# A change to a kernel

A Trainium2 kernel in raw Bass. Each change is traced through the code before it is run; then its result is given, and at the end why.

## The inputs

From the reference program:

~~~python
kernel_name = 'mk_adaln_d2_jaxref_r8_f68f57'
~~~

The reference program's inputs, by name, type and shape:

~~~text
L0_attn_hidden_states: float32 [2, 1024, 128]
L0_attn_Wq: float32 [1024, 128]
L0_attn_Wk: float32 [256, 128]
L0_attn_Wv: float32 [256, 128]
L0_attn_Wo: float32 [128, 1024]
L0_ffn_gate_w: float32 [32, 128]
L0_ffn_w1: float32 [32, 128, 96]
L0_ffn_w3: float32 [32, 128, 96]
L0_ffn_w2: float32 [32, 96, 128]
L0_ffn_e_bias: float32 [32]
L0_c: float32 [2, 128]
L0_wmod: float32 [128, 768]
L1_attn_W_q: float32 [128, 128]
L1_attn_b_q: float32 [128]
L1_attn_W_k: float32 [128, 128]
L1_attn_b_k: float32 [128]
L1_attn_W_v: float32 [128, 128]
L1_attn_b_v: float32 [128]
L1_attn_W_o: float32 [128, 128]
L1_attn_b_o: float32 [128]
L1_ffn_ln1_w: float32 [128]
L1_ffn_ln2_w: float32 [128]
L1_ffn_Wq: float32 [128, 128]
L1_ffn_bq: float32 [128]
L1_ffn_Wk: float32 [128, 32]
L1_ffn_bk: float32 [32]
L1_ffn_Wv: float32 [128, 32]
L1_ffn_bv: float32 [32]
L1_ffn_qn_w: float32 [8]
L1_ffn_kn_w: float32 [8]
L1_ffn_Wg: float32 [8, 8]
L1_ffn_bg: float32 [8]
L1_ffn_Wo: float32 [128, 128]
L1_ffn_bo: float32 [128]
L1_ffn_Wr: float32 [128, 8]
L1_ffn_br: float32 [8]
L1_ffn_W1: float32 [8, 128, 512]
L1_ffn_b1: float32 [8, 512]
L1_ffn_W2: float32 [8, 256, 128]
L1_ffn_b2: float32 [8, 128]
L1_c: float32 [2, 128]
L1_wmod: float32 [128, 768]
~~~

## The kernel

This version passes the check below. Parts that the changes do not touch are left out, as marked.

~~~python
from contextlib import ExitStack
import numpy as np
import concourse.bass as bass
from concourse import mybir
F32 = mybir.dt.float32
F32R = mybir.dt.float32r
BF16 = mybir.dt.bfloat16
U32 = mybir.dt.uint32
ALU = mybir.AluOpType
ACT = mybir.ActivationFunctionType
AX = mybir.AxisListType.X
P = 128
B, S, D = 2, 1024, 128
# ... lines 14 to 16 left out
TPB = S // P
CPB = S // 512
NH, NKV = 16, 4
REP = NH // NKV
# ... lines 21 to 37 left out
def stage_load(nc, k, a):
    with ExitStack() as c:
        sem = lambda n: c.enter_context(nc.semaphore(n))
# ... lines 41 to 120 left out
def stage_ln(nc, k, name, dst, scale, shift, y=None, pre=None, tiles=None, rms=None):
# ... lines 122 to 136 left out
    with nc.Block() as block:
        if y is None:
            @block.sync
            def _(sp):
                sp.wait_ge(k.params_ld, 16 * k.n_params)
        @block.tensor
        def _(pe):
            def turn(ch):
# ... lines 145 to 149 left out
                ins.then_inc(turned, 1)
# ... lines 151 to 157 left out
            def use(ch):
                w = tiles[0]
                if y is not None and ch == 0:
                    pe.wait_ge(added, used.turns + NC)
# ... lines 162 to 167 left out
                for t in range(4 * ch, 4 * ch + 4):
                    if ch:
                        pe.wait_ge(tile_taken, used.tiles + t - 3)
                    nc.tensor.matmul(k.bank(t % 4)[:, 0:width], dst[:, t * P:(t + 1) * P], w,
                                     start=True, stop=True, skip_group_check=True).then_inc(tile_full, 1)
# ... lines 173 to 182 left out
        def _(dve):
# ... lines 184 to 188 left out
            def measure(ch):
                t4 = four(ch)
                if y is not None:
                    dve.wait_ge(turned, used.turns + ch + 1)
                    src = k.bank(ch).rearrange("p (t d) -> p t d", t=4)
                    nc.vector.tensor_tensor(k.x[:, t4, :], src, k.x[:, t4, :], ALU.add).then_inc(added, 1)
                    dve.wait_ge(added, used.turns + ch + 1)
# ... lines 196 to 211 left out
            def take(ch):
                if rms:
                    dve.wait_ge(r_std, ch + 1)
                    nc.vector.reciprocal(k.rms_r[:, four(ch)], k.rms_std[:, four(ch)]).then_inc(r_ready, 1)
                    dve.wait_ge(r_ready, ch + 1)
                for t in range(4 * ch, 4 * ch + 4):
                    dve.wait_ge(tile_full, used.tiles + t + 1)
                    tiles[2](dve, t, k.bank(t % 4)[:, 0:width]).then_inc(tile_taken, 1)
# ... lines 220 to 236 left out
        def _(act):
# ... lines 238 to 275 left out
            out(2)
            if rms:
                rms_deviation(1)
            centre(3)
            if rms:
                rms_deviation(2)
# ... lines 282 to 288 stand in the diff
    CT = P // REP
    UNITS = [(0, kt) for kt in range(4)] + [(1, kt) for kt in range(TPB)]
    NU = len(UNITS)
    STEPS = NU * G
    RING = 3
    LAG = 2
    SCORE_BANKS = 3
    U = 1 + REP // 2
    def unit_lo(n):
        qc, kt = UNITS[n % NU]
        return max(0, kt * P - qc * 512)
    def on_diagonal(n):
        qc, kt = UNITS[n % NU]
        return kt >= 4 * qc
    def closes(n):
        qc, kt = UNITS[n % NU]
        return kt == 4 * qc + 3
    def score_jobs(n):
        size = max(1, 512 // (512 - unit_lo(n)) // 2 * 2) if 512 - unit_lo(n) <= 256 else 1
        return [tuple(range(h, h + size)) for h in range(0, REP, size)]
    first_score = [0]
    diagonals = [0]
# ... lines 311 to 330 left out
    def spread_over(jobs, first, last):
        widths = [512 - unit_lo(n) for n in range(first, last)]
        weights = [3 if job[0] == "proj" else 1 for job in jobs]
        at, upto, done = first, widths[0], 0
        for job, weight in zip(jobs, weights):
# ... lines 336 to 338 left out
            plan.setdefault(at, []).append(job)
# ... lines 340 to 342 left out
    spread_over(woven(1), 4, NU)
    for g in range(2, G):
        spread_over([("turn", g - 1, 1, 0)] + woven(g), NU * (g - 1), NU * g)
    plan.setdefault(NU * (G - 1), []).insert(0, ("turn", G - 1, 1, 0))
    for g in range(G):
        plan.setdefault(NU * g + 10, []).append(("fin", g, 0, 0))
        plan.setdefault(NU * (g + 1) + 6, []).append(("fin", g, 1, 0))
    JOBS = []
    due = {}
    for n in sorted(plan):
        due[n] = list(range(len(JOBS), len(JOBS) + len(plan[n])))
        JOBS += plan[n]
    index = {job: i for i, job in enumerate(JOBS)}
    highs = [0]
    for job in JOBS:
        highs.append(highs[-1] + (job[0] == "proj"))
    def parts(n):
        heads = score_jobs(n) if n < STEPS else [()]
# ... lines 361 to 368 stand in the diff
        wo_ld = [sem("wo_ld0"), sem("wo_ld1")]
        qb_ld = [sem("qb_ld0"), sem("qb_ld1")]
        m_row = [sem("m_row0"), sem("m_row1")]
        sum_ld = [sem("sum_ld0"), sem("sum_ld1")]
        rec_ld = [sem("rec_ld0"), sem("rec_ld1")]
        rec_done, rec_st, on_done = sem("rec_done"), sem("rec_st"), sem("on_done")
        o_act, o_dve, spread_full = sem("o_act"), sem("o_dve"), sem("spread_full")
        rec_dram = nc.dram_tensor(name + "rec_dram", (REP, S), F32, kind="Internal").ap()
        def score_bank(s):
# ... lines 378 to 383 stand in the diff
            return k.sm[:, 16 * qc:16 * qc + 16], k.rs[:, 16 * qc:16 * qc + 16]
        with nc.Block() as block:
            @block.tensor
            def _(pe):
                def job(idx):
                    kind, g, qc, j = JOBS[idx]
# ... lines 390 to 393 left out
                    if kind == "proj":
                        if qc == 0 and j == 0:
                            pe.wait_ge(in_ld[par], 16 * (g // 2 + 1))
                        nc.tensor.matmul(bank, k.wqk[:, par, j * P:(j + 1) * P],
                                         hT[:, b * S + qc * 512:b * S + (qc + 1) * 512],
                                         start=True, stop=True).then_inc(w_full, 1)
                    elif kind == "max":
                        if j == 0:
                            pe.wait_ge(w_free, index["proj", g, qc, U - 1] + 1)
# ... lines 403 to 428 left out
                def scores(n, s, hs):
                    g, (qc, kt) = n // NU, UNITS[n % NU]
                    par = g % 2
                    if kt == 0 and s == first_score[n]:
                        pe.wait_ge(m_row[qc], 64 * (g + 1))
                        pe.wait_ge(qb_ld[qc], 16 * (g + 1))
                    if s >= SCORE_BANKS:
                        pe.wait_ge(p_done, s - SCORE_BANKS + 1)
                    lo = unit_lo(n)
                    w = 512 - lo
                    keys = slice(kt * P, (kt + 1) * P)
                    cols = slice(qc * 512 + lo, (qc + 1) * 512)
                    for at, h in enumerate(hs):
                        out = score_bank(s)[:, at * w:(at + 1) * w]
                        nc.tensor.matmul(out, k.kH[par][:, keys], k.qA[par][:, h, cols], start=True, stop=False)
# ... lines 444 to 449 stand in the diff
                    if on_diagonal(n):
# ... lines 451 to 459 stand in the diff
                        for i in range(2):
# ... lines 461 to 470 stand in the diff
                for idx in due[-1]:
                    job(idx)
                for n in range(STEPS + LAG):
                    for at, (hs, fills) in enumerate(parts(n)):
                        if hs:
# ... lines 476 to 481 stand in the diff
                for p in range(2):
                    nc.tensor.matmul(score_bank(p), k.sel64[:, p, :], k.S64[:, :], start=True,
                                     stop=True).then_inc(spread_full, 1)
                job(index["fin", G - 1, 1, 0])
            @block.vector
            def _(dve):
# ... lines 488 to 494 left out
                def take(idx):
                    kind, g, qc, j = JOBS[idx]
                    par, b = g % 2, g % B
                    bank = k.bank(idx % 2)
                    if kind == "proj":
                        dve.wait_ge(q_hi, highs[idx + 1])
                        cols = slice(qc * 512, (qc + 1) * 512)
                        if j == 0:
                            ins = nc.vector.tensor_tensor(k.kL[par][0:hd, cols], bank[0:hd, :],
                                                          k.kH[par][0:hd, cols].bitcast(F32), ALU.subtract)
                        else:
                            for i in range(2):
                                h = 2 * (j - 1) + i
                                ins = nc.vector.tensor_tensor(k.qA[par][hd:2 * hd, h, cols],
                                                              bank[i * hd:(i + 1) * hd, :],
                                                              k.qA[par][0:hd, h, cols].bitcast(F32), ALU.subtract)
                        ins.then_inc(w_free, 1)
                    elif kind == "max":
                        dve.wait_ge(w_full, idx + 1)
                        qt, ch, h0, n_h = MAXES[qc][j]
                        width = keys_in(qt, ch)
                        out = k.mraw[:, ch, 16 * qc:16 * qc + 16].rearrange("p (h t) -> p h t", t=4)
                        src = bank[:, 0:n_h * width].rearrange("p (h w) -> p h w", w=width)
                        nc.vector.tensor_reduce(out[:, h0:h0 + n_h, qt % 4], src, AX, ALU.max).then_inc(w_free, 1)
                        if j == len(MAXES[qc]) - 1:
                            fold(idx, qc)
                    elif kind == "turn":
                        dve.wait_ge(w_full, idx + 1)
                        if g:
                            dve.wait_ge(m_row[qc], 64 * g)
                        nc.vector.tensor_scalar(k.mT[0:16, qc, :], bank[0:16, 0:P], -1.0, None, ALU.mult)\
                            .then_inc(w_free, 1)
                    else:
                        dve.wait_ge(w_full, idx + 1)
                        yc = y[:, b * S + qc * 512:b * S + (qc + 1) * 512]
                        nc.vector.tensor_tensor(yc, bank, yc, ALU.add).then_inc(w_free, 1)
                def copy_out(n):
                    g, (qc, kt) = n // NU, UNITS[n % NU]
                    cols = slice(qc * 512, (qc + 1) * 512)
                    dve.wait_ge(pv_done, n + 1)
                    if g:
# ... lines 536 to 541 stand in the diff
                    nc.vector.reciprocal(rs, sm).then_inc(rec_done, 1)
                def normalise(g, qc):
                    cols = slice(qc * 512, (qc + 1) * 512)
                    dve.wait_ge(rec_ld[qc], 16 * REP * (g + 1))
                    dve.wait_ge(o_act, 2 * g + qc + 1)
                    nc.vector.tensor_tensor(k.oN64[:, :, cols], k.oU64[:, :, cols], k.rB64[:, :, cols], ALU.mult)\
                        .then_inc(on_done, 1)
                for idx in due[-1]:
                    take(idx)
                for n in range(STEPS + LAG):
                    if n > LAG and closes(n - LAG - 1):
                        copy_out(n - LAG - 1)
                    at = n % NU
                    if at in (3, 5) and n >= NU:
# ... lines 556 to 563 stand in the diff
                for p in range(2):
                    dve.wait_ge(spread_full, p + 1)
                    if p == 0:
                        dve.wait_ge(o_act, 2 * G)
                        dve.wait_ge(on_done, 2 * G - 2)
                    ins = nc.vector.tensor_tensor(k.oN64[:, p, cols], k.oU64[:, p, cols], score_bank(p), ALU.mult)
                ins.then_inc(on_done, 1)
                take(index["fin", G - 1, 1, 0])
            @block.scalar
            def _(act):
                def high(idx):
# ... lines 575 to 577 left out
                    if qc == 0 and j == 0 and g >= 2:
                        act.wait_ge(s_full, first_score[NU * (g - 1)])
                    act.wait_ge(w_full, idx + 1)
                    cols = slice(qc * 512, (qc + 1) * 512)
# ... lines 582 to 587 left out
                def copy_out(n):
                    g, (qc, kt) = n // NU, UNITS[n % NU]
                    act.wait_ge(pv_done, n + 1)
                    if g:
                        act.wait_ge(on_done, 2 * g + qc - 1)
                    nc.scalar.copy(k.oU64[:, 0, qc * 512:(qc + 1) * 512], O[0]).then_inc(o_act, 1)
                for idx in due[-1]:
                    if JOBS[idx][0] == "proj":
                        high(idx)
                for n in range(STEPS + LAG):
                    if n > LAG and closes(n - LAG - 1):
# ... lines 599 to 604 stand in the diff
                            s = first_score[n] + at
                            act.wait_ge(s_full, s + 1)
                            src = score_bank(s)[:, 0:len(hs) * (512 - lo)].rearrange("p (a q) -> p a q", a=len(hs))
                            nc.scalar.activation(probs(n)[:, hs[0]:hs[-1] + 1, lo:512], src, ACT.Exp, scale=scale)\
                                .then_inc(p_done, 1)
                        for idx in fills:
                            if JOBS[idx][0] == "proj":
                                high(idx)
                act.wait_ge(pv_done, STEPS)
                act.wait_ge(on_done, 2 * G - 2)
                nc.scalar.copy(k.oU64[:, 0, 512:1024], O[0])
                nc.scalar.copy(k.oU64[:, 1, 512:1024], O[1]).then_inc(o_act, 1)
            @block.gpsimd
            def _(pool):
                for n in range(STEPS):
                    if on_diagonal(n):
                        lo = unit_lo(n)
                        pool.wait_ge(p_done, first_score[n + 1])
                        tile = probs(n)[:, :, lo:lo + P]
                        nc.gpsimd.affine_select(tile, tile, [[0, REP], [1, P]], ALU.is_ge, 0.0, base=0,
                                                channel_multiplier=-1).then_inc(masked, 1)
            @block.sync
            def _(sp):
                def load(g):
                    if g >= 2:
                        sp.wait_ge(w_full, index["proj", g - 2, 1, U - 1] + 1)
                    sp.dma_start(k.wqk[:, g % 2, :], wqk[g // B]).then_inc(in_ld[g % 2], 16)
                def load_out(kv):
                    if kv >= 2:
                        sp.wait_ge(w_full, index["fin", B * (kv - 2) + 1, 1, 0] + 1)
                    sp.dma_start(k.woG[:, kv % 2, :, :], wo[kv]).then_inc(wo_ld[kv % 2], 16)
# ... lines 636 to 646 left out
                def gather_sums(g, qc):
                    sp.wait_ge(o_dve, 2 * g + qc + 1)
                    for h in range(REP):
                        sp.dma_start(sums_at(qc)[0][CT * h:CT * (h + 1), :],
                                     k.S64[CT * h:CT * h + 1, :]
                                     .rearrange("o (p j) -> o p j", p=CT)).then_inc(sum_ld[qc], 16)
# ... lines 653 to 662 left out
                def follow(idx):
                    kind, g, qc, j = JOBS[idx]
                    if kind == "proj" and j == U - 1:
                        copy_q(g, qc, idx)
                        if qc == 1 and g + 2 < G:
# ... lines 668 to 674 left out
                for idx in due[-1]:
                    follow(idx)
                for n in range(STEPS + LAG):
                    if n > LAG and closes(n - LAG - 1):
                        m = n - LAG - 1
                        gather_sums(m // NU, UNITS[m % NU][0])
                    at = n % NU
                    if at == 3 and n >= NU:
                        spread(n // NU - 1, 1)
                    if at == 7:
# ... lines 685 to 690 stand in the diff
    scale = float(hd) ** -0.5
    TERMS = 4 * hd
    CT = P // REP
    UNITS = [(0, kt) for kt in range(4)] + [(1, kt) for kt in range(TPB)]
    NU = len(UNITS)
    STEPS = NU * G
    RING = 4
    LAG = 2
    SCORE_BANKS = 3
    O_BANK = 7
    def unit_lo(n):
        qc, kt = UNITS[n % NU]
        return max(0, kt * P - qc * 512)
    def on_diagonal(n):
        qc, kt = UNITS[n % NU]
        return kt >= 4 * qc
    def score_jobs(n):
        if 512 - unit_lo(n) > 256:
            return [(h % 2, (h,)) for h in range(REP)]
        return [(i, (i, i + 2)) for i in range(2)]
    first_score = [0]
    for n in range(STEPS):
        first_score.append(first_score[-1] + len(score_jobs(n)))
    diagonals = [0]
# ... lines 715 to 736 left out
    due = {}
    for idx in range(NJ * G):
        due.setdefault(step_of(idx), []).append(idx)
    with ExitStack() as c:
        sem = lambda n: c.enter_context(nc.semaphore(name + n))
        s_full, p_done, masked, pv_done = sem("s_full"), sem("p_done"), sem("masked"), sem("pv_done")
        x_full, x_free, folded, turned = sem("x_full"), sem("x_free"), sem("folded"), sem("turned")
        o_copied = sem("o_copied")
        in_ld = k.a1_in
        m_row = [sem("m_row0"), sem("m_row1")]
        sum_ld, rec_done, rec_st, rec_ld = (sem(n) for n in ("sum_ld", "rec_done", "rec_st", "rec_ld"))
        on_done, o_st, oT_ld, cleared, stored = (sem(n) for n in ("on_done", "o_st", "oT_ld", "cleared", "stored"))
# ... lines 749 to 761 left out
        def probs(n):
            return k.PT8[:, 2 * (n % RING):2 * (n % RING) + 2, :].rearrange("p s (a q) -> p (s a) q", a=2)
        with nc.Block() as block:
            @block.tensor
            def _(pe):
                def max_job(idx):
# ... lines 768 to 782 left out
                    for slot, jj in enumerate(js):
                        for i in range(2):
                            rows = row_tile(i, 64)
                            ins = nc.tensor.matmul(pair[:, i, slot * w:(slot + 1) * w],
# ... lines 787 to 789 left out
                                                   skip_group_check=True)
# ... lines 791 to 800 left out
                def score_job(n, s, i, hs):
# ... lines 802 to 804 left out
                    if s >= SCORE_BANKS:
                        pe.wait_ge(p_done, s - SCORE_BANKS + 1)
                    lo = unit_lo(n)
# ... lines 808 to 815 left out
                def pick(qc):
                    pe.wait_ge(o_copied, 2 * (G - 1) + qc + 1)
                    pe.wait_ge(x_free, NJ * G)
# ... lines 819 to 822 left out
                def values(n):
                    g, (qc, kt) = n // NU, UNITS[n % NU]
                    if on_diagonal(n):
                        pe.wait_ge(masked, diagonals[n + 1])
                    else:
                        pe.wait_ge(p_done, first_score[n + 1])
                    if kt == 0 and n:
                        pe.wait_ge(o_copied, 2 * g + qc)
                    lo = unit_lo(n)
# ... lines 832 to 835 left out
                    ins.then_inc(pv_done, 1)
                for idx in due[-1]:
                    max_job(idx)
                for n in range(STEPS + LAG):
                    jobs = score_jobs(n) if n < STEPS else []
                    fills = list(due.get(n, []))
                    for at in range(max(len(jobs), 1)):
                        if at < len(jobs):
                            score_job(n, first_score[n] + at, *jobs[at])
                        if at % 2 == 1 or not jobs:
# ... lines 846 to 848 left out
                            fills = fills[share:]
# ... lines 850 to 855 left out
            def _(dve):
                def take(idx):
                    g, j = divmod(idx, NJ)
                    kind, qc, n = GROUP_JOBS[j]
                    pair = pair_banks(idx)
                    if kind == "turn":
                        if qc == 0:
                            dve.wait_ge(x_free, idx)
                            nc.vector.tensor_copy(k.mmax[:, 0:16], k.mraw[:, 0, 0:16]).then_inc(folded, 1)
                        else:
                            dve.wait_ge(x_free, idx)
                            nc.vector.tensor_tensor(k.mmax[:, 16:32], k.mraw[:, 0, 16:32], k.mraw[:, 1, 16:32],
                                                    ALU.max).then_inc(folded, 1)
                        dve.wait_ge(x_full, idx + 1)
                        if g:
                            dve.wait_ge(m_row[qc], 64 * g)
                        nc.vector.tensor_scalar(k.mT[0:16, qc, :], pair[0:16, 0, 0:P], -1.0, None, ALU.mult)\
                            .then_inc(x_free, 1)
                        return
                    dve.wait_ge(x_full, idx + 1)
                    qt, ch, js = MAXES[qc][n]
                    w = keys_in(qt, ch)
                    out = k.mraw[:, ch, 16 * qc:16 * qc + 16].rearrange("p (i j t) -> p i j t", i=2, j=2)
                    src = pair[:, :, 0:len(js) * w].rearrange("p i (j w) -> p i j w", w=w)
                    nc.vector.tensor_reduce(out[:, :, js[0]:js[-1] + 1, qt % 4], src, AX, ALU.max).then_inc(x_free, 1)
                def recips(g):
                    dve.wait_ge(sum_ld, 16 * REP * (g + 1))
                    nc.vector.reciprocal(k.rs[:, :], k.sm[:, :]).then_inc(rec_done, 1)
                def normalise(g):
                    dve.wait_ge(rec_ld, 16 * REP * (g + 1))
                    if g:
                        dve.wait_ge(o_st, 16 * REP * g)
                    nc.vector.tensor_tensor(k.oN8[:, :], oU[g % 2], k.rB[:, 0:S], ALU.mult).then_inc(on_done, 1)
                def last_outputs(qc):
                    dve.wait_ge(x_full, NJ * G + qc + 1)
                    dve.wait_ge(on_done, G - 1)
                    cols = slice(qc * 512, (qc + 1) * 512)
                    nc.vector.reciprocal(k.rB[LAST, cols], k.bank(3 + 2 * qc)[LAST, :]).then_inc(rec_done, 1)
                    dve.wait_ge(rec_done, G + qc)
# ... lines 895 to 908 left out
            def _(act):
                def copy_out(n):
                    g, (qc, kt) = n // NU, UNITS[n % NU]
                    act.wait_ge(pv_done, n + 1)
# ... lines 913 to 917 left out
                for b in range(B):
                    for part in range(2):
                        cols = slice(part * T + b * S, part * T + (b + 1) * S)
                        act.dma_start(q_dram[:, part * hd:(part + 1) * hd, b * S:(b + 1) * S],
                                      qh[:, cols].bitcast(F32)).then_inc(stored, 16)
                        for copy in range(2):
                            at = (2 * part + copy) * hd
                            act.dma_start(k_dram[:, at:at + hd, b * S:(b + 1) * S],
                                          kh[:, cols].bitcast(F32)).then_inc(stored, 16)
                for n in range(STEPS + LAG):
                    if n < STEPS:
                        lo = unit_lo(n)
                        if n >= RING:
                            act.wait_ge(pv_done, n - RING + 1)
                        for at, (i, hs) in enumerate(score_jobs(n)):
# ... lines 933 to 936 left out
                            nc.scalar.activation(dst, src, ACT.Exp, scale=scale).then_inc(p_done, 1)
# ... lines 938 to 940 left out
            def _(pool):
                pool.wait_ge(stored, 16 * STORES)
# ... lines 943 to 948 left out
                for n in range(STEPS):
                    if on_diagonal(n):
                        lo = unit_lo(n)
                        pool.wait_ge(p_done, first_score[n + 1])
                        tile = probs(n)[:, :, lo:lo + P]
                        nc.gpsimd.affine_select(tile, tile, [[0, REP], [1, P]], ALU.is_ge, 0.0, base=0,
                                                channel_multiplier=-1).then_inc(masked, 1)
            @block.sync
            def _(sp):
                def load(g):
# ... lines 959 to 961 left out
                    if g >= 3:
                        sp.wait_ge(s_full, first_score[NU * (g - 2)])
# ... lines 964 to 982 left out
                def gather_sums(g):
                    sp.wait_ge(o_copied, 2 * g + 2)
                    for h in range(REP):
                        row = CT * h + hd
                        sp.dma_start(k.sm[CT * h:CT * (h + 1), :], oU[g % 2][row:row + 1, :]
                                     .rearrange("o (p j) -> o p j", p=CT)).then_inc(sum_ld, 16)
                def spread(g):
                    sp.wait_ge(rec_done, g + 1)
                    sp.dma_start(rec_dram.rearrange("h (p j) -> (h p) j", p=CT), k.rs[:, :]).then_inc(rec_st, 16)
# ... lines 992 to 995 left out
                def store(g):
                    kv, b = divmod(g, B)
                    sp.wait_ge(on_done, g + 1)
                    for h in range(REP):
                        sp.dma_start(o_dram[kv * REP + h, :, b * S:(b + 1) * S],
                                     k.oN8[CT * h:CT * h + hd, :]).then_inc(o_st, 16)
                rows(0, 0)
                rows(0, 1)
                sp.wait_ge(stored, 16 * STORES)
# ... lines 1005 to 1017 left out
                sp.wait_ge(o_st, 16 * REP * (G - 1))
                sp.dma_start(oT[:, 0:S], o_dram[:, :, 0:S].rearrange("h d q -> (h d) q")).then_inc(oT_ld, 16)
                sp.dma_start(oT[0:LAST.start, S:T], o_dram[0:NH - REP, :, S:T].rearrange("h d q -> (h d) q"))\
                    .then_inc(oT_ld, 16)
                sp.wait_ge(oT_ld, 32)
def stage_experts(nc, k, name, E, M, MT, hT, wa, wb, wd, bias, comb_dram, b2, finish, choose, prepare=None):
    with ExitStack() as c:
        sem = lambda n: c.enter_context(nc.semaphore(name + n))
        sb = lambda n, s, d=F32: c.enter_context(nc.sbuf_tensor(name + n, s, d))
        ld_up = [sem("ldu0"), sem("ldu1")]
        ld_dn = [sem("ldd0"), sem("ldd1")]
        ld = [sem("ld0"), sem("ld1")]
        h_high, h_low = sem("h_high"), sem("h_low")
        w_high, w_low = sem("w_high"), sem("w_low")
        f_full, f_high = sem("f_full"), sem("f_high")
        up_full, up_free = sem("up_full"), sem("up_free")
        s_full, a_full, a_free = sem("s_full"), sem("a_full"), sem("a_free")
        prepared = sem("prepared")
        wUp = sb("wUp", [P, 2, 2 * MT * M])
        wD = sb("wD", [P, 2, MT * D])
        bi = sb("bias", [P, 2, 2 * MT])
        JOBS = NC * MT
        parts = 4 if choose.gated else 1
        NLD = 16 * (parts + (bias is not None))
        CE, logits = choose.E, choose.logits
        scored, weights, turned, copied, stored, rows_full, rows_taken, links = (
            sem(n) for n in ("scored", "weights", "turned", "copied", "stored", "rows_full", "rows_taken", "links"))
        score, comb = (k.oU_flat[:, i * NT * CE:(i + 1) * NT * CE].rearrange("p (t e) -> p t e", t=NT)
                       for i in range(2))
        top = sb("top", [P, NT, 8])
        tot = sb("tot", [P, 2, NT])
        UP = 2 * MT * M
        hH, hL = (k.qA[0][:, 2 * i:2 * i + 2, :].rearrange("p s q -> p (s q)") for i in range(2))
        wf = k.qA[1][:, :, :].rearrange("p s q -> p (s q)")
        wH = [wf[:, par * UP:(par + 1) * UP] for par in range(2)]
        wL = [wf[:, (2 + par) * UP:(3 + par) * UP] for par in range(2)]
        dH = [k.kH[par][0:M, 0:MT * D] for par in range(2)]
# ... lines 1055 to 1069 left out
        with nc.Block() as block:
            @block.sync
            def _(sp):
                def one(x, e):
                    return x[bass.ds(e, 1)].rearrange("o p n -> (o p) n")
                def load_up(e, par):
                    sp.dma_start(wUp[:, par, 0:MT * M], one(wa, e)).then_inc(ld_up[par], 16)
                    sp.dma_start(wUp[:, par, MT * M:UP], one(wb, e)).then_inc(ld_up[par], 16)
                def load_down(e, par):
                    sp.dma_start(wD[0:M, par, :], one(wd, e)).then_inc(ld_dn[par], 16)
                def load(e, par):
# ... lines 1081 to 1084 left out
                    if bias is not None:
                        sp.dma_start(bi[:, par, :], one(bias, e)).then_inc(ld[par], 16)
# ... lines 1087 to 1089 left out
                if bias is not None:
                    sp.dma_start(bi[:, 0, :], one(bias, 0)).then_inc(ld[0], 16)
                sp.wait_ge(copied, NC)
                copies = comb_dram.shape[0] // CE
                rows = comb_dram.rearrange("(e r) t -> e r t", r=copies)
                for r in range(copies):
                    sp.dma_start(rows[:, r, :], k.cT[0:CE, :]).then_inc(stored, 16)
                sp.wait_ge(stored, 16 * copies)
# ... lines 1098 to 1106 left out
            def _(pe):
# ... lines 1108 to 1121 left out
                def down(e, par, i):
# ... lines 1123 to 1127 left out
                    closing = isinstance(e, int) and e == E - 1 and m == MT - 1
                    for r, (w, f) in enumerate(((dH, fH), (dH, fL), (dL, fH))):
                        ins = nc.tensor.matmul(acc(ch), w[par][:, m * D:(m + 1) * D], f[0:M, i % 2, :],
                                               start=(opens and r == 0), stop=(closing and r == 2),
                                               skip_group_check=True)
                    ins.then_inc(a_free, 1)
                up(0, 0, 0)
                pe.wait_ge(weights, 1)
                for t in range(NT):
                    ins = nc.tensor.transpose(acc(t // 4)[0:CE, (t % 4) * P:(t % 4 + 1) * P], comb[:, t, :],
                                              k.ident[:, :])
                    if t % 4 == 3:
                        ins.then_inc(turned, 1)
                for ch in range(NC):
                    if ch == 1:
                        up(0, 0, 1)
                    pe.wait_ge(copied, ch + 1)
                    nc.tensor.matmul(acc(ch), k.sel[0:CE, choose.sel, :], k.cT[0:CE, ch * 512:(ch + 1) * 512],
                                     start=True, stop=True, skip_group_check=True).then_inc(rows_full, 1)
                if b2 is not None:
                    for ch in range(NC):
                        pe.wait_ge(rows_taken, ch + 1)
# ... lines 1150 to 1164 left out
            def _(act):
# ... lines 1166 to 1175 left out
                for ch in range(NC):
                    cols = slice(ch * 512, (ch + 1) * 512)
                    nc.scalar.copy(hH[:, cols], hT[:, cols]).then_inc(h_high, 1)
                    if ch == 0 and choose.gated:
                        nc.scalar.activation(score[:, :, :], logits[:, :, :], ACT.Sigmoid).then_inc(scored, 1)
# ... lines 1181 to 1183 left out
                if MT > 1:
                    for ch in range(NC):
                        act.wait_ge(rows_full, ch + 1)
                        nc.scalar.copy(k.cb[:, 0, ch * 512:(ch + 1) * 512], acc(ch)).then_inc(rows_taken, 1)
# ... lines 1188 to 1223 left out
            def _(dve):
                dve.sem_inc(up_free, 2)
                dve.sem_inc(a_free, 2)
                def low(n, i):
                    dve.wait_ge(f_high, n + 1)
                    nc.vector.tensor_tensor(fL[0:M, i % 2, :], k.hid[0:M, i % 2, :], fH[0:M, i % 2, :].bitcast(F32),
                                            ALU.subtract).then_inc(a_full, 1)
                def low_part(ch):
                    cols = slice(ch * 512, (ch + 1) * 512)
                    dve.wait_ge(h_high, ch + 1)
                    nc.vector.tensor_tensor(hL[:, cols], hT[:, cols], hH[:, cols].bitcast(F32), ALU.subtract)\
                        .then_inc(h_low, 1)
                n_links = [0]
                def link(ins):
                    n_links[0] += 1
                    ins.then_inc(links, 1)
                    dve.wait_ge(links, n_links[0])
                def low_weights(n, out, whole, high):
                    dve.wait_ge(w_high, n + 1)
                    nc.vector.tensor_tensor(out, whole, high.bitcast(F32), ALU.subtract).then_inc(w_low, 1)
                low_part(0)
                if choose.gated:
                    dve.wait_ge(scored, 1)
                    link(nc.vector.tensor_tensor(logits[:, :, :], score[:, :, :],
                                                 choose.e_bias.unsqueeze(1).broadcast_to((P, NT, CE)), ALU.add))
# ... lines 1249 to 1255 left out
                if choose.gated:
                    link(nc.vector.scalar_tensor_tensor(out=comb[:, :, :], in0=comb[:, :, :], scalar=CHOSEN,
                                                        in1=score[:, :, :], op0=ALU.is_equal, op1=ALU.mult))
                    link(nc.vector.tensor_reduce(tot[:, 0, :], comb[:, :, :], AX, ALU.add))
                    link(nc.vector.reciprocal(tot[:, 1, :], tot[:, 0, :]))
                    nc.vector.tensor_tensor(comb[:, :, :], comb[:, :, :], column(tot[:, 1, :], NT, CE), ALU.mult)\
                        .then_inc(weights, 1)
                else:
                    nc.vector.tensor_scalar(comb[:, :, :], comb[:, :, :], CHOSEN, None, ALU.is_equal)\
                        .then_inc(weights, 1)
                for ch in range(NC):
                    if ch + 1 < NC:
                        low_part(ch + 1)
                    dve.wait_ge(turned, ch + 1)
                    nc.vector.tensor_copy(k.cT[0:CE, ch * 512:(ch + 1) * 512], acc(ch)[0:CE, :]).then_inc(copied, 1)
                def expert(e, par, half, first=False, last=False):
# ... lines 1272 to 1275 left out
                    for i in range(JOBS):
# ... lines 1277 to 1284 left out
                        else:
                            nc.vector.scalar_tensor_tensor(out=mul, in0=ga[0:M, :], scalar=bi[0:M, par, m:m + 1],
                                                           in1=gate, op0=ALU.add, op1=ALU.mult).then_inc(up_free, 1)
# ... lines 1288 to 1291 left out
                        if first and MT == 1:
                            dve.wait_ge(rows_full, ch + 1)
                            rows = acc(ch)
                        elif first and m == 0:
                            dve.wait_ge(rows_taken, ch + 1)
# ... lines 1297 to 1301 left out
                        if i == 3 and not last:
                            low_weights(2 * e + 3, dL[1 - par], wD[0:M, 1 - par, :], dH[1 - par])
                pairs(dve, expert)
                low(JOBS * E - 1, 1)
                if b2 is not None:
                    dve.wait_ge(prepared, NC)
                    for ch in range(NC):
                        dve.wait_ge(a_free, 2 + JOBS * (E - 1) + MT * (ch + 1))
                        finish(dve, ch, acc(ch))
def stage_linear(nc, k, hT, y):
    with ExitStack() as c:
        sem = lambda n: c.enter_context(nc.semaphore("lin" + n))
        sb = lambda n, s, d=F32: c.enter_context(nc.sbuf_tensor("lin" + n, s, d))
        ones, proj, taken, decayed, kv_full, kv_ready, q_turned, qT_ready = (
            sem(n) for n in ("ones", "proj", "taken", "decayed", "kv_full", "kv_ready", "q_turned", "qT_ready"))
        out_full, den_done, o_copied, rec_done, o_ready, o_turned, oT_ready, y_full = (
            sem(n) for n in ("out_full", "den_done", "o_copied", "rec_done", "o_ready", "o_turned", "oT_ready",
                             "y_full"))
# ... lines 1320 to 1326 left out
        with nc.Block() as block:
            @block.tensor
            def _(pe):
                pe.wait_ge(ones, 1)
# ... lines 1331 to 1383 left out
            def _(dve):
                nc.vector.memset(qkv[:, :, 3 * D:3 * D + 1], 1.0).then_inc(ones, 1)
                for t in range(NT):
                    dve.wait_ge(proj, t + 1)
                    nc.vector.tensor_tensor(qkv[:, t, 0:3 * D], k.bank(t % 2)[:, 0:3 * D], k.row("lin_b"),
                                            ALU.add).then_inc(taken, 1)
# ... lines 1390 to 1418 left out
def stage_rope(nc, k, qkv, sel8):
    HQK = NH + NKV
    hd = D // NH
    with ExitStack() as c:
        sem = lambda n: c.enter_context(nc.semaphore("rope" + n))
        sb = lambda n, s, d=F32: c.enter_context(nc.sbuf_tensor("rope" + n, s, d))
        chain = k.ln_sems[0]
        rotated, sq_ready, var_ready, std_ready, ready, turned, high, low, padded = (
            sem(n) for n in ("rotated", "sq", "var", "std", "ready", "turned", "high", "low", "padded"))
# ... lines 1428 to 1435 left out
        with nc.Block() as block:
            @block.vector
            def _(dve):
# ... lines 1439 to 1443 left out
                for b in range(B):
# ... lines 1445 to 1448 left out
                    lo, hi = slice(0, hd // 2), slice(hd // 2, hd)
# ... lines 1450 to 1456 left out
                for b in range(B):
# ... lines 1458 to 1460 left out
                    nc.vector.tensor_scalar(ms[:, 0, heads(b)], ms[:, 0, heads(b)], 1.0 / hd, RMS_EPS, ALU.mult,
                                            ALU.add).then_inc(var_ready, 1)
# ... lines 1463 to 1528 left out
            def _(sp):
                sp.dma_start(k.sel8, sel8).then_inc(k.a1_in[0], 16)
                sp.wait_ge(padded, 2)
                for b in range(B):
                    sp.wait_ge(low, 2 * CPB * (b + 1))
                    for i in range(2):
                        for j in range(2):
                            head = (i + 2 * j) * hd
# ... lines 1537 to 1541 left out
def stage_gate(nc, k, hT, oT, h2T, ln, w, bias, logits):
    g = sq = k.tmp1_flat
    E = logits.shape[2]
    with ExitStack() as c:
        sem = lambda n: c.enter_context(nc.semaphore("gate" + n))
# ... lines 1547 to 1554 left out
        with nc.Block() as block:
            @block.tensor
            def _(pe):
# ... lines 1558 to 1561 left out
                def sums(ch):
                    pe.wait_ge(squared, NC + ch + 1)
                    for t in range(4):
                        tile = slice((4 * ch + t) * P, (4 * ch + t + 1) * P)
                        nc.tensor.matmul(by_tile(ch)[:, t, 0:E], hT[:, tile], w, start=True, stop=True,
                                         skip_group_check=True)
# ... lines 1568 to 1644 left out
def stage_finish(nc, k, y, out):
    with ExitStack() as c:
        stored = k.params_ld
        turned, added, used = k.ln_sems[2], k.ln_sems[3], k.ln_used
        rows = out.rearrange("b (t p) d -> p (b t) d", p=P)
        with nc.Block() as block:
            @block.tensor
            def _(pe):
                for t in range(NT):
                    ins = nc.tensor.transpose(k.bank(t // 4)[:, (t % 4) * P:(t % 4 + 1) * P],
                                              y[:, t * P:(t + 1) * P], k.ident[:, :])
                    if t % 4 == 3:
                        ins.then_inc(turned, 1)
            @block.vector
            def _(dve):
                for ch in range(NC):
                    dve.wait_ge(turned, used.turns + ch + 1)
                    t4 = slice(4 * ch, 4 * ch + 4)
                    nc.vector.tensor_tensor(k.x[:, t4, :], k.bank(ch).rearrange("p (t d) -> p t d", t=4),
                                            k.x[:, t4, :], ALU.add).then_inc(added, 1)
            @block.sync
            def _(sp):
                for ch in range(NC):
                    t4 = slice(4 * ch, 4 * ch + 4)
                    sp.wait_ge(added, used.turns + ch + 1)
                    sp.dma_start(rows[:, t4, :], k.x[:, t4, :]).then_inc(stored, 16)
                sp.wait_ge(stored, 16 * (k.n_params + NC))
COLS = ["lin_bo", "bg", "ffn_bo", "ln1", "ln2", "q_w", "k_w"]
ROWS = [("e_bias", 32), ("lin_b", 3 * D), ("ffn_b", 192), ("br", 8)]
def program(nc, a, out):
    k = Core()
    with ExitStack() as c:
# ... lines 1677 to 1680 left out
        k.hT = sb("hT", [P, T])
# ... lines 1682 to 1714 left out
        k.wqk = sb("wqk", [P, 2, 3 * P])
# ... lines 1716 to 1736 left out
        k.ones = sb("ones", [P, P])
# ... lines 1738 to 1754 left out
        at = 0
# ... lines 1756 to 1759 left out
        k.col = lambda nme: k.cols[:, COLS.index(nme):COLS.index(nme) + 1]
# ... lines 1761 to 1765 left out
        k.ln_sems = [c.enter_context(nc.semaphore("ln_" + n)) for n in (
            "chain", "scaled", "turned", "added", "spread", "stds", "ready", "xn_dve", "xn_act", "back", "out",
            "tile_full", "tile_taken", "squared", "r_std", "r_ready", "summed")]
        k.ln_used = Core()
        k.ln_used.all = k.ln_used.turns = k.ln_used.tiles = k.ln_links = 0
        k.params_ld = c.enter_context(nc.semaphore("params_ld"))
        k.a0_in = [c.enter_context(nc.semaphore("a0in_ld" + n)) for n in "01"]
        k.a1_in = [c.enter_context(nc.semaphore("a1in_ld" + n)) for n in "012"]
        stage_load(nc, k, a)
        m0 = lambda j: (lambda b: k.mod_col(0, j, b))
        m1 = lambda j: (lambda b: k.mod_col(1, j, b))
# ... lines 1777 to 1783 stand in the diff
        def store_logits(E, bias):
            def store(dve, t, bank):
                o = k.logits[:, t, 0:E]
                if bias is None:
                    return nc.vector.tensor_copy(o, bank)
                return nc.vector.tensor_tensor(o, bank, bias, ALU.add)
            return store
        stage_ln(nc, k, "n1", k.hT, m0(4), m0(3), k.y, scale_y, (k.gate0[:, :], 32, store_logits(32, None)))
# ... lines 1792 to 1798 left out
        stage_experts(nc, k, "e0", 24, P, 1, k.hT, a["w1"], a["w3"], a["w2"], None, comb0, None, finish0, choose0)
        stage_ln(nc, k, "n2", k.hT, m1(1), m1(0), k.y)
        stage_linear(nc, k, k.hT, k.y)
        def store_qkv(dve, t, bank):
            return nc.vector.scalar_tensor_tensor(out=ffn_qkv[:, t, :], in0=bank, scalar=k.rms_r[:, t:t + 1],
                                                  in1=k.row("ffn_b"), op0=ALU.mult, op1=ALU.add)
# ... lines 1805 to 1818 left out
def constants():
# ... lines 1820 to 1835 left out
    head = i // hd
# ... lines 1837 to 1855 left out
def layout(inp):
# ... lines 1857 to 1867 left out
    wqk = np.concatenate([wk, wk, wq], axis=2).transpose(1, 0, 2)
    wo0 = t("L0_attn_Wo").reshape(NKV, 2, P, D).transpose(0, 2, 1, 3)
# ... lines 1870 to 1901 left out
~~~

## The check

Each version is built for the chip and then run in the instruction-level simulator with its race detector on. The run must end, and the outputs must be finite and agree with the reference within bounds. A version can fail by a data race, a semaphore race, a deadlock, NaN or inf, wrong values, a read of memory that it has not written, or a refusal by the build. The simulator fills memory that was never written with NaN and refuses most reads of bytes that still belong to an earlier tile. The race detector takes semaphore waits and drains, with what follows from them, as order. Queue order serves between TensorE's matmuls and transposes, except in the row-tile case below; on another engine it does not order a compute instruction's write after an earlier compute instruction's read, whatever the distance. It also counts as data races, when nothing orders them, two engines on one PSUM bank and 32-partition quadrant, reads included; two matmuls from different row tiles of one tiling mode into one bank and quadrant; and two Pool instructions in which different Q7 cores both read or both write the same 16 partitions, the cores being counted from each operand's start partition. A wait on an engine's compute instruction covers its earlier compute instructions. Most reads of SBUF or PSUM bytes last written under another tensor's name are refused, padding included.

## Change 1, to the kernel above

~~~diff
--- before.py
+++ after.py
@@ -282,7 +282,7 @@
             out(3)
             if rms:
                 rms_deviation(3)
-def stage_attention64(nc, k, name, hT, wqk, wo, y):
+def stage_attention64(nc, k, name, hT, wqk, wo, y, x):
     G = NKV * B
     hd = 64
     scale = float(hd) ** -0.5
@@ -361,8 +361,24 @@
         fills = due.get(n, [])
         size = -(-len(fills) // len(heads))
         return [(hs, fills[size * i:size * (i + 1)]) for i, hs in enumerate(heads)]
+    PAIRS = [n for n in range(STEPS) if n % NU in (0, 4, 6, 8) and n != NU * (G - 1) + 8]
+    closing = {n + (3 if on_diagonal(n) else 2): n for n in PAIRS}
+    paired = {n + i for n in PAIRS for i in range(2)}
+    adds = {}
+    for n in PAIRS:
+        if on_diagonal(n):
+            adds.setdefault((n + 1, 3), []).append((n, "edge", 0))
+            adds.setdefault((n + 2, 0), []).append((n, "both", 0))
+            adds.setdefault((n + 2, 1), []).append((n, "both", 2))
+        else:
+            for h in range(3):
+                adds.setdefault((n + 1, h + 1), []).append((n, "head", h))
+            adds.setdefault((n + 2, 0), []).append((n, "head", 3))
     with ExitStack() as c:
         sem = lambda n: c.enter_context(nc.semaphore(name + n))
+        paired_up, x_ld = sem("paired_up"), sem("x_ld")
+        added = lambda n: 3 * sum(m <= n and on_diagonal(m) for m in PAIRS) + \
+            4 * sum(m <= n and not on_diagonal(m) for m in PAIRS)
         w_full, w_free, q_hi, folded = sem("w_full"), sem("w_free"), sem("q_hi"), sem("folded")
         s_full, p_done, masked, pv_done = sem("s_full"), sem("p_done"), sem("masked"), sem("pv_done")
         in_ld = k.a0_in
@@ -378,6 +394,8 @@
             return k.bank(2 + s % SCORE_BANKS)
         O = [k.bank(5), k.bank(6)]
         SUMS = k.bank(7)
+        PAIR = k.x[:, :, :].rearrange("p t d -> p (t d)").rearrange("p (h q) -> p h q", h=REP)
+        closed_by = {n: m - LAG for m, n in closing.items()}
         def probs(n):
             return k.P64[n % RING]
         def sums_at(qc):
@@ -444,6 +462,18 @@
                         ins = nc.tensor.matmul(out, k.kL[par][0:hd + 1, keys], k.qB[par][0:hd + 1, h, cols],
                                                start=False, stop=True)
                     ins.then_inc(s_full, 1)
+                def opened(n):
+                    g, (qc, kt) = n // NU, UNITS[n % NU]
+                    if kt == 0 and n:
+                        pe.wait_ge(o_act, 2 * g + qc)
+                        pe.wait_ge(o_dve, 2 * g + qc)
+                def pair_sums(n):
+                    opened(n)
+                    lo = unit_lo(n)
+                    pe.wait_ge(paired_up, added(n))
+                    for h in range(REP):
+                        nc.tensor.matmul(SUMS[CT * h:CT * (h + 1), lo:512], k.ones[:, 0:CT], PAIR[:, h, lo:512],
+                                         start=(UNITS[n % NU][1] == 0), stop=False, skip_group_check=True)
                 def values(n):
                     g, (qc, kt) = n // NU, UNITS[n % NU]
                     kv, b = divmod(g, B)
@@ -451,9 +481,7 @@
                         pe.wait_ge(masked, diagonals[n + 1])
                     else:
                         pe.wait_ge(p_done, first_score[n + 1])
-                    if kt == 0 and n:
-                        pe.wait_ge(o_act, 2 * g + qc)
-                        pe.wait_ge(o_dve, 2 * g + qc)
+                    opened(n)
                     lo = unit_lo(n)
                     first, last = kt == 0, closes(n)
                     for p in range(2):
@@ -461,10 +489,10 @@
                             for half in range(2):
                                 at = 2 * i + half
                                 v = k.V[:, b * TPB + kt, kv * hd + half * CT:kv * hd + (half + 1) * CT]
-                                nc.tensor.matmul(O[p][CT * at:CT * (at + 1), lo:512], v,
+                                ins = nc.tensor.matmul(O[p][CT * at:CT * (at + 1), lo:512], v,
                                                  probs(n)[:, 2 * p + i, lo:512], start=first, stop=last,
                                                  skip_group_check=True)
-                    for h in range(REP):
+                    for h in range(0 if n in paired else REP):
                         ins = nc.tensor.matmul(SUMS[CT * h:CT * (h + 1), lo:512], k.ones[:, 0:CT],
                                                probs(n)[:, h, lo:512], start=first, stop=last, skip_group_check=True)
                     ins.then_inc(pv_done, 1)
@@ -476,6 +504,8 @@
                             scores(n, first_score[n] + at, hs)
                         for idx in fills:
                             job(idx)
+                    if n in closing:
+                        pair_sums(closing[n])
                     if n >= LAG:
                         values(n - LAG)
                 pe.wait_ge(o_dve, 2 * G)
@@ -536,6 +566,23 @@
                         dve.wait_ge(on_done, 2 * g + qc - 1)
                     nc.vector.tensor_copy(k.S64[:, :], SUMS)
                     nc.vector.tensor_copy(k.oU64[:, 1, cols], O[1]).then_inc(o_dve, 1)
+                def add(n, what, h):
+                    lo = unit_lo(n)
+                    at = PAIRS.index(n)
+                    if at and what != "both":
+                        dve.wait_ge(pv_done, closed_by[PAIRS[at - 1]] + 1)
+                    if what == "head":
+                        dve.wait_ge(p_done, first_score[n + 1] + h + 1)
+                        ins = nc.vector.tensor_tensor(PAIR[:, h, :], probs(n)[:, h, :], probs(n + 1)[:, h, :], ALU.add)
+                    elif what == "edge":
+                        dve.wait_ge(masked, diagonals[n + 1])
+                        ins = nc.vector.tensor_copy(PAIR[:, :, lo:lo + P], probs(n)[:, :, lo:lo + P])
+                    else:
+                        dve.wait_ge(masked, diagonals[n + 2])
+                        hs = slice(h, h + 2)
+                        ins = nc.vector.tensor_tensor(PAIR[:, hs, lo + P:512], probs(n)[:, hs, lo + P:512],
+                                                      probs(n + 1)[:, hs, lo + P:512], ALU.add)
+                    ins.then_inc(paired_up, 1)
                 def recips(g, qc):
                     sm, rs = sums_at(qc)
                     dve.wait_ge(sum_ld[qc], 16 * REP * (g + 1))
@@ -556,8 +603,11 @@
                         (recips if at == 3 else normalise)(n // NU - 1, 1)
                     if at in (7, 9):
                         (recips if at == 7 else normalise)(n // NU, 0)
-                    for idx in due.get(n, []):
-                        take(idx)
+                    for at, (hs, fills) in enumerate(parts(n)):
+                        for one in adds.get((n, at), []):
+                            add(*one)
+                        for idx in fills:
+                            take(idx)
                 cols = slice(512, 1024)
                 dve.wait_ge(pv_done, STEPS)
                 nc.vector.reciprocal(k.S64[:, :], SUMS).then_inc(o_dve, 1)
@@ -599,6 +649,8 @@
                         copy_out(n - LAG - 1)
                     if n >= RING and n < STEPS:
                         act.wait_ge(pv_done, n - RING + 1)
+                        if n - RING in paired:
+                            act.wait_ge(paired_up, added(n - RING))
                     for at, (hs, fills) in enumerate(parts(n)):
                         if hs:
                             lo = unit_lo(n)
@@ -685,6 +737,11 @@
                         spread(n // NU, 0)
                     for idx in due.get(n, []):
                         follow(idx)
+                    if n == NU * (G - 1) + 10:
+                        sp.wait_ge(pv_done, closed_by[PAIRS[-1]] + 1)
+                        sp.dma_start(k.x[:, :, :], x.rearrange("b (t p) d -> p (b t) d", p=P))\
+                            .then_inc(k.params_ld, 16)
+                sp.wait_ge(x_ld, 16)
 def stage_attention8(nc, k, name, q_dram, k_dram, o_dram, oT):
     G = NKV * B
     hd = D // NH
@@ -1777,7 +1834,7 @@
         def store_v(dve, t, bank):
             return nc.vector.tensor_copy(k.V[:, t, :], bank)
         stage_ln(nc, k, "n0", k.hT, m0(1), m0(0), tiles=(k.wv0[:, :], 256, store_v))
-        stage_attention64(nc, k, "a0", k.hT, a["wqk0"], a["wo0"], k.y)
+        stage_attention64(nc, k, "a0", k.hT, a["wqk0"], a["wo0"], k.y, a["x"])
         def scale_y(act, ch):
             yc = k.y[:, ch * 512:(ch + 1) * 512]
             return nc.scalar.activation(yc, yc, ACT.Identity, scale=k.mod_col(0, 2, ch // CPB))
~~~

### Trace

1. The hunks in order:
 - `stage_attention64` gains an argument `x`.
 - New Python tables `PAIRS`, `closing`, `paired`, `adds`; new semaphores `paired_up`, `x_ld`; new count `added(n)`.
 - `PAIR` is a `[P, 4, 512]` view of `k.x`; `closed_by` maps a pair to the unit whose values follow its sums.
 - PE: `opened`, `pair_sums` (writes `SUMS`, bank 7, reads `PAIR`).
 - PE `values`: the O matmul result is bound to `ins`; the sums loop is empty for paired units; `pair_sums` is called before `values(n - LAG)`.
 - DVE: `add` writes `PAIR` and increments `paired_up`; the step loop walks `parts(n)`.
 - ACT: an extra wait on `paired_up` before a `probs` slot is reused.
 - SP: at step `NU * (G - 1) + 10`, a DMA reloads `k.x` from `x`; after the loop, `sp.wait_ge(x_ld, 16)`.
 - The call passes `a["x"]`.

2. Numbers. G = 8, NU = 12, STEPS = 96, RING = 3, LAG = 2. Pairs start at 0, 4, 6, 8 modulo 12, without 92. Units 0 and 8 are diagonal (`kt >= 4 * qc`), so `closing` gives 3→0, 6→4, 8→6, 11→8, and the last is 92→90. `closed_by` is 1, 4, 6, 9, ..., 90. PAIR needs 4 × 512 = 2048 columns, and k.x holds B·S/P = 16 tiles of 128, also 2048. No new SBUF is taken.

3. Do the `adds` keys name parts that exist? An edge sits at (n+1, 3); unit 1 has lo 128 and width 384, so size 1 and four parts. The both jobs sit at (n+2, 0) and (n+2, 1); unit 2 has lo 256, width 256, size 2, two parts. Heads sit at (5, 1..3) and (6, 0), where units 5 and 6 have width 512 and four parts. The last pair, 90, uses steps 91 and 92, below 96. Every add is issued, and the slices of `fills` still cover all the jobs.

4. Does `added(n)` agree with the increments? A diagonal pair gives edge + both + both = 3, and another gives 4 heads. `added(0)` = 3, `added(4)` = 7, `added(8)` = 3+4+4+3 = 14. They agree.

5. Can PE read PAIR before it is written? `pe.wait_ge(paired_up, added(n))` precedes the matmuls. For pair 0, the edge copy fills columns 0:128 of all heads and the two both jobs fill 128:512. The matmul reads `lo:512` with lo 0. A non-diagonal pair fills whole rows. Covered.

6. Can DVE overwrite PAIR while PE reads? Pair 4 waits `pv_done >= 2`; value 2 comes from `values(1)` at PE step 3, after `pair_sums(0)` in the same step. A wait on a TensorE instruction covers the earlier ones. Pair 6 waits for 5 (PE step 6), pair 8 for 7 (step 8), and pair 12 for 10 (step 11). "both" omits the wait, but its edge was issued earlier on DVE behind that wait. This closes.

7. Are `probs` reads ordered? A head waits `p_done >= first_score[n+1] + h + 1`, which is head h of unit n+1. The edge waits for the mask of unit n, the both jobs for that of n+1. ACT at step 3 reuses slot 0 and waits `paired_up >= 3`; at step 7 it reuses unit 4's slot and waits 7. Both reuses are ordered after the DVE reads.

8. Does that close a cycle? At step 6 DVE does `copy_out(3)` first, needing pv_done 4 from PE step 5, then head 3 of pair 4, needing exps of unit 5. PE at step 6 issues the scores, then waits o_act 1, o_dve 1 and paired_up 7. ACT's step 6 exps need pv_done 4 and slot 3, an unpaired unit. At step 3 ACT needs DVE step 2, whose adds wait only for the mask of unit 1 and whose jobs wait for PE's of that step. No cycle.

9. Does the SUMS group open properly? Unit 0: `pair_sums(0)` at step 3 starts it over 0:512, and units 2 and 3 add with start False; `values(3)` stops. Unit 4: `pair_sums(4)` at step 6 starts it, after `opened` has waited for the DVE copy of SUMS. Paired units make no sums matmuls, and `ins` is then the last O matmul, so `pv_done` still rises by one per unit. Unit 92, left out of PAIRS, adds its own sums with units 93 to 95. Correct.

10. The reload. SP at step 94 waits `pv_done >= 91`, reached after `pair_sums(90)`, so the DMA overwrites PAIR after its last read. The DMA is written `.then_inc(k.params_ld, 16)`.

11. Who increments `x_ld`? It is created by `paired_up, x_ld = sem("paired_up"), sem("x_ld")` inside this function's ExitStack. It is a local name introduced by this diff, so no left-out passing line can refer to it. The diff's only other use is `sp.wait_ge(x_ld, 16)`. No increment exists. Its value stays at the initial one, and a wait for 16 is never met. SP does not reach the end of its block, so the block does not finish.

12. Would another fault appear before it? The extra 16 on `params_ld` would also disturb `stage_finish`, which waits `16 * (k.n_params + NC)` on the same semaphore and could pass one store early. That stage lies after the stuck block. The reload itself is ordered by step 10. Operands are legal: DVE adds SBUF tensors, PE reads SBUF into PSUM, SP writes SBUF.

13. Weighing. The pair sums hold on counts, slots and bank 7. The certain fault is SP's wait on `x_ld`, which holds on every schedule at the end of the first attention stage. The early pass of `stage_finish` is later and unreachable. The forecast is a hang with SP waiting on `x_ld`.

Verdict before the run: it deadlocks (chance of passing: 2 in 100).

### Result

The version deadlocked.

~~~text
DeadlockException: Deadlock detected!
simulate(): machine quiescent with 5 timeline(s) still parked — deadlock:
  The program has branches, so an instruction said to be still to come may never run.
  Core 0: SP is stuck at I-6463 (UnconditionalBranch, just after kernel.py:742): a0x_ld (Sem129) is 0 and must be >= 16. Nothing found on this core adds to it.
  Core 0: PL is stuck at I-6473 (EventSemaphore, just after kernel.py:676): barrier_Pool_Activation_PE_DVE_SP_gather (Sem96) is 3 and must be >= 4. SP I-6470 (Drain, just after kernel.py:742) would add 1, but comes 1 instruction after I-6463, where SP is stuck; 40 more instructions would add to it.
  Core 0: PE is stuck at I-6467 (EventSemaphore, just before kernel.py:148): barrier_Pool_Activation_PE_DVE_SP_release (Sem97) is 0 and must be >= 1. PL I-6474 (EventSemaphore) would add 4, but comes 1 instruction after I-6473, where PL is stuck; 10 more instructions would add to it.
  Core 0: DVE is stuck at I-6469 (EventSemaphore, just before kernel.py:194): barrier_Pool_Activation_PE_DVE_SP_release (Sem97) is 0 and must be >= 1. PL I-6474 (EventSemaphore) would add 4, but comes 1 instruction after I-6473, where PL is stuck; 10 more instructions would add to it.
  Core 0: ACT is stuck at I-6465 (EventSemaphore, just before kernel.py:1840): barrier_Pool_Activation_PE_DVE_SP_release (Sem97) is 0 and must be >= 1. PL I-6474 (EventSemaphore) would add 4, but comes 1 instruction after I-6473, where PL is stuck; 10 more instructions would add to it.
~~~

## Trying a fix

Step 11 found this fault: SP is stuck because a0x_ld (Sem129) is 0 and must be >= 16. The reload increments `k.params_ld` instead. Redirecting that increment supplies the missing completion and also restores the count that step 12 names for `stage_finish`; dropping the wait would lose the reload's ordering.

~~~diff
--- before.py
+++ after.py
@@ -741,5 +741,5 @@
                         sp.wait_ge(pv_done, closed_by[PAIRS[-1]] + 1)
                         sp.dma_start(k.x[:, :, :], x.rearrange("b (t p) d -> p (b t) d", p=P))\
-                            .then_inc(k.params_ld, 16)
+                            .then_inc(x_ld, 16)
                 sp.wait_ge(x_ld, 16)
 def stage_attention8(nc, k, name, q_dram, k_dram, o_dram, oT):
~~~

The one reload adds 16 to `x_ld`, so SP's wait is met only after `k.x` has landed, and `params_ld` keeps its old count for `stage_finish`. PAIR's last PE read precedes the DMA through `pv_done`. The remaining risk is in stages hidden by the deadlock: wrong values if the left-out initial load lays out `k.x` differently, or rounding of the pair sums. Both look unlikely. Chance of passing: 91 in 100.

The patched version stopped with an error in the simulator.

~~~text
RuntimeError: Attempt to update semaphore #125 e1links but uncleared and last updated by ld_mod
~~~

### A second try, on top of the first

The first fault is gone: the deadlock no longer appears, and one that it hid now shows. Semaphore #125, `e1links`, is updated although `ld_mod` last updated it and nothing cleared it. Stages open their semaphores in their own ExitStack, and the first message gave `a0x_ld` number 129, so numbers likely advance until the supply ends and then return to used ones. The change set this off by creating two more, `paired_up` and `x_ld`. One repair is to restore the old total. The reload can finish on `sum_ld[0]`, whose gathers reach 16 * 4 * 8 = 512, making its wait 528. PE's two closing increments can continue `s_full` beyond `first_score[STEPS]`, which removes `spread_full`. These places serve because their counts stand in printed lines, unlike those of stages sharing global semaphores.

~~~diff
--- before.py
+++ after.py
@@ -377,5 +377,5 @@
     with ExitStack() as c:
         sem = lambda n: c.enter_context(nc.semaphore(name + n))
-        paired_up, x_ld = sem("paired_up"), sem("x_ld")
+        paired_up = sem("paired_up")
         added = lambda n: 3 * sum(m <= n and on_diagonal(m) for m in PAIRS) + \
             4 * sum(m <= n and not on_diagonal(m) for m in PAIRS)
@@ -389,5 +389,5 @@
         rec_ld = [sem("rec_ld0"), sem("rec_ld1")]
         rec_done, rec_st, on_done = sem("rec_done"), sem("rec_st"), sem("on_done")
-        o_act, o_dve, spread_full = sem("o_act"), sem("o_dve"), sem("spread_full")
+        o_act, o_dve = sem("o_act"), sem("o_dve")
         rec_dram = nc.dram_tensor(name + "rec_dram", (REP, S), F32, kind="Internal").ap()
         def score_bank(s):
@@ -512,5 +512,5 @@
                 for p in range(2):
                     nc.tensor.matmul(score_bank(p), k.sel64[:, p, :], k.S64[:, :], start=True,
-                                     stop=True).then_inc(spread_full, 1)
+                                     stop=True).then_inc(s_full, 1)
                 job(index["fin", G - 1, 1, 0])
             @block.vector
@@ -613,5 +613,5 @@
                 nc.vector.reciprocal(k.S64[:, :], SUMS).then_inc(o_dve, 1)
                 for p in range(2):
-                    dve.wait_ge(spread_full, p + 1)
+                    dve.wait_ge(s_full, first_score[STEPS] + p + 1)
                     if p == 0:
                         dve.wait_ge(o_act, 2 * G)
@@ -741,6 +741,6 @@
                         sp.wait_ge(pv_done, closed_by[PAIRS[-1]] + 1)
                         sp.dma_start(k.x[:, :, :], x.rearrange("b (t p) d -> p (b t) d", p=P))\
-                            .then_inc(x_ld, 16)
-                sp.wait_ge(x_ld, 16)
+                            .then_inc(sum_ld[0], 16)
+                sp.wait_ge(sum_ld[0], 16 * (REP * G + 1))
 def stage_attention8(nc, k, name, q_dram, k_dram, o_dram, oT):
     G = NKV * B
~~~

The stage creates as many semaphores as before the change, so `e1links` should regain its old number. DVE waits for 512 on `sum_ld[0]` at step 91, before pair 90's adds, and the reload follows those through `paired_up` and `pv_done`. ACT's waits on `s_full` count only earlier PE increments. The remaining risks are a left-out use of `spread_full`, the initial layout of `k.x`, and the values of the pair sums. Chance of passing: 86 in 100.

The patched version passed the check.

The last run confirms the two tries together in the simulator; the patched version was not run on a chip. The patch cures both faults and keeps the pair sums, the reload and its final wait. It gives up only the separate `x_ld` and `spread_full`, and no overlap. The two mergers were not tested apart, so the run does not show that both were needed. The tries' account of recycled numbers rests partly on left-out stages.

## Why change 1 failed

The first fault is decided by a rule that comes from the code and the message: a wait needs an increment on its own semaphore. Before the change there was no reload and no such wait. A chip would hang too: the Trainium skill's page on debugging hangs lists an unsatisfiable semaphore wait as a usual cause.

The second fault has another rule: the number of a semaphore that has been updated may serve again under another name only once its value is back at zero, as after a clear, because counts such as those of `links` start from zero. The Trainium skill's quick reference gives 256 hardware semaphores per NeuronCore, so what one stage creates takes from a supply that later stages share. The run with only the increment mended broke this rule, and the run with two semaphores fewer passed. Before the change the smaller total, and the reuse of `k.ln_sems`, `k.a0_in` and `k.params_ld`, likely kept every stage off numbers already updated and not cleared.

The trace in hindsight. Step 11 decided the first fault, and needed no left-out line. One step is false in part. Step 8 says "ACT's step 6 exps need pv_done 4 and slot 3, an unpaired unit"; with `RING = 3`, unit 6 uses slot 0 and reuses the place of unit 3. The wait for pv_done 4 and the word unpaired are right. The other fault, which step 12 names, 16 too many on `k.params_ld`, which would let `stage_finish` pass a wait one store early, is absent from the patched version; its effect was not run. Step 1 lists the new semaphores and step 2 counts SBUF, but no step counts semaphores, and that fault showed only once the hang was gone. The patched version keeps the pair sums, so the counts and orders of steps 3 to 9, apart from that slot, stand in the simulator.

To carry over. When a change adds a semaphore with a wait at the end of a block, find the instruction that increments that very semaphore, and check that the DMA it stands for does not increment another one whose later waits count exact totals. Count the new semaphores against the supply of the whole program too, since a later stage may be the one that runs short.
